# A change to a kernel

A Trainium2 kernel in Tile for eight cores. Each change is traced through the code before it is run; then its result is given, and at the end why.

## The inputs

From the reference program:

~~~python
kernel_name = 'mk_seq_postln_d1_jaxref_r2_810fc7'
_drawn_inputs = setup_float32
def setup_float32(seed: int=0):
    np.random.seed(seed)
    _w = jnp.asarray
    def _L0_attn_setup():
        import jax, jax.numpy as jnp
        import numpy as np
        NUM_HEADS = 16
        key = jax.random.key(0)
        kx, kq, kk, kv = jax.random.split(key, 4)
        N, S, D = (2, 2048, 512)
        scale = 1.0 / np.sqrt(D)
        x = jax.random.normal(kx, (N, S, D), dtype=jnp.float32)
        Wq = jax.random.normal(kq, (D, D), dtype=jnp.float32) * scale
        Wk = jax.random.normal(kk, (D, D), dtype=jnp.float32) * scale
        Wv = jax.random.normal(kv, (D, D), dtype=jnp.float32) * scale
        return {'x': x, 'Wq': Wq, 'Wk': Wk, 'Wv': Wv}
    _L0_attn_in = _L0_attn_setup()
    def _L0_ffn_setup():
        import jax, jax.numpy as jnp
        import numpy as np
        MAX_VAL = 100.0
        key = jax.random.key(0)
        k1, k2, k3 = jax.random.split(key, 3)
        B, S, D_IN, D_OUT = (4, 4096, 512, 512)
        x = jax.random.normal(k1, (B, S, D_IN), dtype=jnp.float32)
        weights = jax.random.normal(k2, (D_OUT, D_IN), dtype=jnp.float32)
        scale = jnp.ones((D_OUT,), dtype=jnp.float32)
        bias = jax.random.normal(k3, (D_OUT,), dtype=jnp.float32)
        return {'x': x, 'weights': weights, 'scale': scale, 'bias': bias}
    _L0_ffn_in = _L0_ffn_setup()
    _d = {'L0_attn_x': _L0_attn_in['x'], 'L0_attn_Wq': _L0_attn_in['Wq'], 'L0_attn_Wk': _L0_attn_in['Wk'], 'L0_attn_Wv': _L0_attn_in['Wv'], 'L0_ffn_weights': _L0_ffn_in['weights'], 'L0_ffn_scale': _L0_ffn_in['scale'], 'L0_ffn_bias': _L0_ffn_in['bias']}
    _x0 = _d['L0_attn_x']
    _d['L0_attn_x'] = jax.random.normal(jax.random.fold_in(jax.random.key(0), 1), (4, 2048, 512), dtype=_x0.dtype)
    del _x0
    return _d
def setup_float32(seed=0):
    import zlib
    import numpy as np
    out = dict(_drawn_inputs(seed))
    spreads = {'L0_ffn_scale': (1.0, 0.2)}
    factors = {}
    for name, (base, spread) in spreads.items():
        noise = np.random.default_rng([zlib.crc32(name.encode()), seed]).standard_normal(out[name].shape)
        drawn = base * np.exp(spread * noise) if base else spread * noise
        out[name] = jnp.asarray(drawn.astype(out[name].dtype))
    for name, factor in factors.items():
        out[name] = (out[name] * factor).astype(out[name].dtype)
    return out
def setup_inputs():
    return {k: jnp.asarray(v).astype(jnp.bfloat16) for k, v in setup_float32(0).items()}
~~~

## The kernel

This version passes the check below.

~~~python
from concourse import mybir, bass
N_CORES = 8
BLOCKS = [(0, 0, 512), (0, 512, 512), (1, 0, 512), (1, 512, 512), (2, 0, 512), (3, 0, 512),
          (2, 512, 512), (3, 512, 256), (3, 768, 256)]
RING = 32
def input_shard_spec():
    return {}
def kernel(tc, ins, outs):
    nc = tc.nc
    bf = mybir.dt.bfloat16
    f32 = mybir.dt.float32
    ACT = mybir.ActivationFunctionType
    ALU = mybir.AluOpType
    ET = mybir.EngineType
    PSUM = bass.MemoryType.PSUM
    x = ins["L0_attn_x"]
    Wq, Wk, Wv = ins["L0_attn_Wq"], ins["L0_attn_Wk"], ins["L0_attn_Wv"]
    Wf, fs, fb = ins["L0_ffn_weights"], ins["L0_ffn_scale"], ins["L0_ffn_bias"]
    out = outs[0]
    out_rows = out[:, :, :].rearrange("n s d -> (n s) d").rearrange("(r t p) d -> t p r d", r=8, p=128)
    scale = 1.0 / (32.0 ** 0.5)
    xf = x[:, :, :].rearrange("n s d -> (n s) d")
    pid = nc.sync.partition_id()
    own = nc.sync.snap(pid * 1024)
    oth = nc.sync.snap((pid // 2) * 2048 + ((pid + 1) % 2) * 1024)
    import contextlib
    with contextlib.ExitStack() as es:
        const = es.enter_context(tc.tile_pool(name="const", bufs=1))
        work = es.enter_context(tc.tile_pool(name="work", bufs=3))
        psS = es.enter_context(tc.tile_pool(name="psS", bufs=1, space=PSUM))
        psO = es.enter_context(tc.tile_pool(name="psO", bufs=1, space=PSUM))
        Wqk = const.tile([128, 8, 512], bf, name="Wqk")
        WqT, WkT = Wqk[:, 0:4, :], Wqk[:, 4:8, :]
        WvT = const.tile([128, 4, 512], bf, name="WvT")
        WfT = const.tile([128, 4, 512], bf, name="WfT")
        xTs = [const.tile([128, 8, 512], bf, name=f"xT{j}") for j in range(2)]
        xT = [xTs[j // 2][:, 4 * (j % 2):4 * (j % 2) + 4, :] for j in range(4)]
        KT = const.tile([128, 4, 2048], bf, name="KT")
        QT = const.tile([128, 4, 1024], bf, name="QT")
        V = const.tile([128, 16, 512], bf, name="V")
        ring = const.tile([128, RING, 512], bf, name="ring")
        xr = const.tile([128, 8, 512], bf, name="xr")
        w0 = [ring[:, 24 + i, :] for i in range(3)]
        scb = const.tile([128, 512], bf, name="scb")
        brow = const.tile([128, 512], bf, name="brow")
        orow = const.tile([128, 128], bf, name="orow")
        ident = const.tile([128, 128], bf, name="ident")
        sel = const.tile([128, 4], bf, name="sel")
        ones = const.tile([128, 32], bf, name="ones")
        mhalf = const.tile([128, 4], f32, name="mhalf")
        nc.scalar.preload_act_table_set("natural_log_exp_and_others")
        nc.sync.dma_start(out=w0[0], in_=Wk[0:128, :])
        nc.sync.dma_start(out=w0[1], in_=Wq[0:128, :])
        nc.sync.dma_start(out=xr[:, 0:4, :], in_=xf[bass.ds(own, 512), :].rearrange("(t p) d -> p t d", p=128))
        nc.sync.dma_start(out=w0[2], in_=Wv[0:128, :])
        def load_wT(dst, src, r0, r1):
            for c in range(4):
                nc.sync.dma_start_transpose(dst[:, c, r0:r1], src[r0:r1, c * 128:(c + 1) * 128])
        def load_xT(ck):
            base = own if ck < 2 else oth
            for c in range(4):
                nc.sync.dma_start_transpose(xT[ck][:, c, :],
                                            xf[bass.ds(base + (ck % 2) * 512, 512), c * 128:(c + 1) * 128])
        load_xT(1)
        load_xT(2)
        load_xT(3)
        load_wT(WqT, Wq, 128, 512)
        load_wT(WkT, Wk, 128, 512)
        load_wT(WvT, Wv, 128, 512)
        load_wT(WfT, Wf, 0, 512)
        nc.sync.dma_start(out=xr[:, 4:8, :], in_=xf[bass.ds(own + 512, 512), :].rearrange("(t p) d -> p t d", p=128))
        warm = const.tile([128, 256], bf, name="warm")
        nc.vector.memset(warm[:], 0.0)
        nc.gpsimd.memset(ident[:], 0.0)
        nc.gpsimd.affine_select(out=ident[:], in_=ident[:], compare_op=ALU.not_equal, fill=1.0,
                                base=0, pattern=[[-1, 128]], channel_multiplier=1)
        nc.vector.memset(ones[:], 1.0)
        nc.vector.memset(mhalf[:], -0.5)
        nc.gpsimd.memset(sel[:], 0.0)
        nc.gpsimd.affine_select(out=sel[:], in_=sel[:], compare_op=ALU.not_equal, fill=1.0,
                                base=0, pattern=[[-32, 4]], channel_multiplier=1)
        nc.vector.memset(brow[:], 0.0)
        nc.vector.memset(orow[:], 0.0)
        nc.vector.memset(orow[0:1, :], 1.0)
        nc.gpsimd.dma_start(out=brow[0:1, :], in_=fb[:].rearrange("(a d) -> a d", a=1))
        nc.gpsimd.dma_start(out=scb[:], in_=fs[:].rearrange("(a d) -> a d", a=1).to_broadcast([128, 512]))
        def misc(shape=(128, 512)):
            return psO.tile(list(shape), f32, name="misc", tag="misc")
        late = []
        def later(fn):
            late.append(fn)
        def run_late():
            while late:
                late.pop(0)()
        def proj_K(g, ck, ps=None):
            p = ps if ps is not None else misc()
            for c in range(4):
                nc.tensor.matmul(p[:, :], lhsT=WkT[:, c, g * 128:(g + 1) * 128], rhs=xT[ck][:, c, :],
                                 start=(c == 0), stop=(c == 3))
            later(lambda: nc.vector.tensor_copy(KT[:, g, ck * 512:(ck + 1) * 512], p[:, :]))
        def proj_Q(g, j, act=False, ps=None):
            p = ps if ps is not None else misc()
            for c in range(4):
                nc.tensor.matmul(p[:, :], lhsT=WqT[:, c, g * 128:(g + 1) * 128], rhs=xT[j][:, c, :],
                                 start=(c == 0), stop=(c == 3))
            if act:
                nc.scalar.copy(QT[:, g, j * 512:(j + 1) * 512], p[:, :])
            else:
                later(lambda: nc.vector.tensor_copy(QT[:, g, j * 512:(j + 1) * 512], p[:, :]))
        def proj_V(g, ck):
            p = misc((128, 4, 128))
            for i in range(4):
                for c in range(4):
                    nc.tensor.matmul(p[:, i, :], lhsT=xT[ck][:, c, i * 128:(i + 1) * 128],
                                     rhs=WvT[:, c, g * 128:(g + 1) * 128],
                                     start=(c == 0), stop=(c == 3), skip_group_check=True)
            later(lambda: nc.vector.tensor_copy(V[:, ck * 4:(ck + 1) * 4, g * 128:(g + 1) * 128], p[:]))
        def prep_ffn(c):
            t = work.tile([128, 512], bf, name="wsgn", tag="wsgn")
            nc.vector.tensor_scalar(t[:], WfT[:, c, :], scalar1=0.0, scalar2=2.0, op0=ALU.is_ge, op1=ALU.mult)
            nc.vector.scalar_tensor_tensor(WfT[:, c, :], t[:], -1.0, scb[:], op0=ALU.add, op1=ALU.mult)
        units = []
        ustart = []
        for bi, (g, q0, qn) in enumerate(BLOCKS):
            m = 512 // qn
            ustart.append(len(units))
            for kg in range(16 // m):
                for h in range(4):
                    units.append((bi, g, kg, h, q0, qn, m))
        ustart.append(len(units))
        n_units = len(units)
        chunks = []
        s = 0
        sz = 3
        while s < n_units:
            e = min(s + sz, n_units)
            chunks.append((s, e))
            s = e
            sz = 5 - sz
        S_tiles = {}
        pvt = {}
        def emit_S(ci):
            s, e = chunks[ci]
            big = ci % 2 == 0
            t = psS.tile([128, 3 if big else 2, 512], f32, name="SA" if big else "SB", tag="SA" if big else "SB")
            S_tiles[ci] = t
            mm = max(units[u][6] for u in range(s, e))
            for k in range(mm):
                for u in range(s, e):
                    bi, g, kg, h, q0, qn, m = units[u]
                    if k >= m:
                        continue
                    kt = kg * m + k
                    nc.tensor.matmul(t[:, u - s, k * qn:(k + 1) * qn],
                                     lhsT=KT[32 * h:32 * h + 32, g, kt * 128:(kt + 1) * 128],
                                     rhs=QT[32 * h:32 * h + 32, g, q0:q0 + qn],
                                     start=True, stop=True, skip_group_check=True)
        def emit_exp(ci):
            s, e = chunks[ci]
            t = S_tiles.pop(ci)
            a = s
            while a < e:
                b = min(e, (a // RING + 1) * RING)
                nc.scalar.activation(ring[:, a % RING:a % RING + (b - a), :], t[:, a - s:b - s, :], ACT.Exp, scale=scale)
                a = b
        def emit_PV(s, e):
            for u in range(s, e):
                bi, g, kg, h, q0, qn, m = units[u]
                if kg == 0 and h == 0:
                    pvt[bi] = (psO.tile([128, 512], f32, name="pv", tag="pv"),
                                    psO.tile([128, 512], f32, name="sm", tag="sm"))
            mm = max(units[u][6] for u in range(s, e))
            for k in range(mm):
                for u in range(s, e):
                    bi, g, kg, h, q0, qn, m = units[u]
                    if k >= m:
                        continue
                    kt = kg * m + k
                    pv = pvt[bi][0]
                    nc.tensor.matmul(pv[32 * h:32 * h + 32, 0:qn],
                                     lhsT=V[:, kt, g * 128 + h * 32:g * 128 + h * 32 + 32],
                                     rhs=ring[:, u % RING, k * qn:(k + 1) * qn],
                                     start=(kt == 0), stop=(kt == 15), skip_group_check=True)
        def emit_add(o):
            bi, g, kg, h, q0, qn, m = units[o * 8]
            r0 = (o * 8) % RING
            pa = work.tile([128, 2048], bf, name="pa", tag="pa", bufs=2)
            if m == 1:
                nc.vector.tensor_tensor(pa[:].rearrange("p (a b) -> p a b", a=4), ring[:, r0:r0 + 4, :],
                                        ring[:, r0 + 4:r0 + 8, :], op=ALU.add)
            else:
                nc.vector.tensor_tensor(pa[:].rearrange("p (a b) -> p a b", a=8), ring[:, r0:r0 + 8, 0:256],
                                        ring[:, r0:r0 + 8, 256:512], op=ALU.add)
            return pa
        def emit_sum(o, pa):
            bi, g, kg, h, q0, qn, m = units[o * 8]
            sm = pvt[bi][1]
            n_o = (16 // m) * 4 // 8
            oo = o - ustart[bi] // 8
            if m == 1:
                todo = [[pa[:, hh * 512:(hh + 1) * 512] for hh in range(4)]]
            else:
                parts = 256 // qn
                todo = []
                for a in range(2):
                    for k in range(parts):
                        todo.append([pa[:, (a * 4 + hh) * 256 + k * qn:(a * 4 + hh) * 256 + (k + 1) * qn] for hh in range(4)])
            for i, row in enumerate(todo):
                for hh in range(4):
                    nc.tensor.matmul(sm[32 * hh:32 * hh + 32, 0:qn], lhsT=ones[:], rhs=row[hh],
                                     start=(oo == 0 and i == 0), stop=(oo == n_o - 1 and i == len(todo) - 1),
                                     skip_group_check=True)
        def group_evac(bi, g, q0, qn, act=False):
            pv, sm = pvt.pop(bi)
            aT = work.tile([128, 512], bf, name="aT", tag="aT", bufs=2)
            sT = work.tile([128, 512], bf, name="sT", tag="sT", bufs=2)
            nc.vector.tensor_copy(sT[:, 0:qn], sm[:, 0:qn])
            if act:
                nc.scalar.copy(aT[:, 0:qn], pv[:, 0:qn])
            else:
                nc.vector.tensor_copy(aT[:, 0:qn], pv[:, 0:qn])
            return aT, sT
        def group_rows(bi, g, q0, qn, aT, sT, alloc=misc):
            nt = qn // 128
            p = alloc((128, 4, 4))
            for t in range(nt):
                nc.tensor.matmul(p[:, t, :], lhsT=sT[:, t * 128:(t + 1) * 128], rhs=sel[:], start=True, stop=True,
                                 skip_group_check=True)
            rc = work.tile([128, 4, 4], f32, name="rc", tag="rc")
            later(lambda: nc.vector.reciprocal(rc[:, 0:nt, :], p[:, 0:nt, :]))
            return rc
        def group_rows2(bi, g, q0, qn, aT, rc, alloc=misc):
            nt = qn // 128
            p = alloc((128, 4, 128))
            for t in range(nt):
                nc.tensor.matmul(p[:, t, :], lhsT=aT[:, t * 128:(t + 1) * 128], rhs=ident[:], start=True, stop=True,
                                 skip_group_check=True)
            t0 = q0 // 128
            def fin():
                an = work.tile([128, 4, 128], f32, name="an", tag="an", bufs=2)
                nc.vector.tensor_tensor(an[:, 0:nt, :].rearrange("p t (h e) -> p t h e", h=4),
                                        p[:, 0:nt, :].rearrange("p t (h e) -> p t h e", h=4),
                                        rc[:, 0:nt, :].unsqueeze(3).to_broadcast([128, nt, 4, 32]), op=ALU.mult)
                eng = nc.vector if bi == len(BLOCKS) - 1 else nc.gpsimd
                eng.tensor_tensor(out=xr[:, t0:t0 + nt, g * 128:(g + 1) * 128], in0=an[:, 0:nt, :],
                                  in1=xr[:, t0:t0 + nt, g * 128:(g + 1) * 128], op=ALU.add)
            later(fin)
        def ln_stats(src, tag):
            nt = len(src)
            mv = work.tile([128, 4, 2], f32, name="mv" + tag, tag="mv" + tag)
            for t in range(nt):
                st = work.tile([128, 6], f32, name="st", tag="st")
                nc.vector.bn_stats(st[:], src[t])
                nc.vector.bn_aggr(mv[:, t, :], st[:])
            rs = work.tile([128, 4], f32, name="rs" + tag, tag="rs" + tag)
            nc.gpsimd.tensor_scalar(rs[:, 0:nt], mv[:, 0:nt, 1], scalar1=1e-5, scalar2=None, op0=ALU.add)
            nc.gpsimd.tensor_tensor(out=rs[:, 0:nt], in0=rs[:, 0:nt], in1=mhalf[:, 0:nt], op=ALU.pow)
            return mv, rs
        def ln_apply(dst, src, mv, rs, t, eng):
            eng.tensor_scalar(dst, src, scalar1=mv[:, t, 0:1], scalar2=rs[:, t:t + 1],
                                    op0=ALU.subtract, op1=ALU.mult)
        evs = [xTs[0], xTs[1], Wqk] + [const.tile([128, 8, 512], bf, name=f"ev{t}") for t in range(5)]
        evs = [evs[3], evs[4], evs[5], evs[6], evs[7], evs[0], evs[1], evs[2]]
        hb = {}
        hT = {}
        h2 = {}
        l1 = {}
        l2 = {}
        def ln1_stats(t):
            l1[t] = ln_stats([xr[:, t, :]], "a")
        def ln1_apply(t, eng):
            hb[t] = work.tile([128, 512], bf, name="hb", tag="hb", bufs=4)
            ln_apply(hb[t][:], xr[:, t, :], *l1.pop(t), 0, eng)
        def h_tr(t, alloc=misc, act=False):
            p = alloc((128, 4, 128))
            for c in range(4):
                nc.tensor.matmul(p[:, c, :], lhsT=hb[t][:, c * 128:(c + 1) * 128], rhs=ident[:], start=True, stop=True,
                                 skip_group_check=True)
            hT[t] = work.tile([128, 4, 128], bf, name="hT", tag="hT", bufs=2)
            if act:
                nc.scalar.copy(hT[t][:], p[:, :, :])
            else:
                later(lambda: nc.vector.tensor_copy(hT[t][:], p[:, :, :]))
        def ffn(t, alloc=misc, eng=None):
            p = alloc((128, 512))
            for c in range(4):
                nc.tensor.matmul(p[:, :], lhsT=hT[t][:, c, :], rhs=WfT[:, c, :], start=(c == 0), stop=False)
            nc.tensor.matmul(p[:, :], lhsT=orow[:], rhs=brow[:], start=False, stop=True)
            def fin():
                y = work.tile([128, 512], f32, name="y", tag="y", bufs=2)
                nc.vector.tensor_scalar(y[:], p[:, :], scalar1=100.0, scalar2=-100.0, op0=ALU.min, op1=ALU.max)
                h2[t] = work.tile([128, 512], f32, name="h2", tag="h2", bufs=3)
                (eng or nc.gpsimd).tensor_tensor(out=h2[t][:], in0=y[:], in1=hb[t][:], op=ALU.add)
            later(fin)
        def ln2_stats(t):
            l2[t] = ln_stats([h2[t][:]], "b")
        ccs = {}
        def open_cc():
            cm = tc.collective(replica_groups=[list(range(8))], shared_outs=[e[:] for e in evs], sems=8)
            ccs["cc"] = es.enter_context(cm)
        def send(t, eng):
            cc = ccs["cc"]
            fo = work.tile([128, 512], bf, name="fo", tag="fo", bufs=3)
            ln_apply(fo[:], h2[t][:], *l2.pop(t), 0, eng)
            inc = cc.remote_dma_broadcast_einops(evs[t][:], fo[:], remote_sem=cc.sems[t], repeat="R p f -> S p R f")
            cc.wait_inc(cc.sems[t], inc, acquire=[evs[t][:]])
            nc.sync.dma_start(out=out_rows[t], in_=evs[t][:])
        fill = []
        def at(it, fn):
            fill.append((it, len(fill), fn))
        def run_fill(it, n=100):
            fill.sort(key=lambda z: (z[0], z[1]))
            while fill and n and fill[0][0] <= it:
                fill.pop(0)[2]()
                n -= 1
        def bank(i):
            if i < 3:
                return psS.tile([128, 3, 512], f32, name="SA", tag="SA")
            return psS.tile([128, 2, 512], f32, name="SB", tag="SB")
        with tc.manual_schedule(engines={ET.PE, ET.Activation, ET.DVE}):
            def po(tag):
                return psO.tile([128, 512], f32, name=tag, tag=tag)
            wm = po("misc")
            for i in range(22):
                nc.tensor.matmul(wm[:, 0:256], lhsT=warm[:, 0:128], rhs=warm[:, 0:256], start=True, stop=True,
                                 skip_group_check=True)
            def tr4(ps, srcs):
                for i, sr in enumerate(srcs):
                    nc.tensor.matmul(ps[:, i * 128:(i + 1) * 128], lhsT=sr, rhs=ident[:],
                                     start=True, stop=True, skip_group_check=True)
            def as4(ps):
                return ps.rearrange("p (c d) -> p c d", c=4)
            p = po("pv")
            tr4(p, [w0[0][:, c * 128:(c + 1) * 128] for c in range(4)])
            nc.vector.tensor_copy(WkT[:, :, 0:128], as4(p[:]))
            p = po("sm")
            tr4(p, [w0[1][:, c * 128:(c + 1) * 128] for c in range(4)])
            nc.scalar.copy(WqT[:, :, 0:128], as4(p[:]))
            spots = [bank(0)[:, 0, :], bank(3)[:, 0, :], po("misc"), po("pv")]
            for c in range(4):
                tr4(spots[c], [xr[:, t, c * 128:(c + 1) * 128] for t in range(4)])
                if c % 2 == 0:
                    nc.vector.tensor_copy(xT[0][:, c, :], spots[c][:, :])
                else:
                    nc.scalar.copy(xT[0][:, c, :], spots[c][:, :])
            proj_K(0, 0, ps=po("sm"))
            run_late()
            proj_Q(0, 0, act=True, ps=bank(3)[:, 0, :])
            def wv0():
                m0 = misc()
                tr4(m0, [w0[2][:, c * 128:(c + 1) * 128] for c in range(4)])
                nc.vector.tensor_copy(WvT[:, :, 0:128], as4(m0[:]))
            at(0, wv0)
            at(0, lambda: proj_V(0, 0))
            for i, fn in enumerate([lambda: proj_K(0, 1), lambda: proj_V(0, 1), lambda: proj_K(0, 2),
                                    lambda: proj_V(0, 2), lambda: proj_K(0, 3), lambda: proj_V(0, 3),
                                    lambda: proj_Q(0, 1)]):
                at([1, 3, 4, 6, 7, 9, 11][i], fn)
            first = {1: 2, 2: 4, 3: 5}
            second = {1: 3, 2: 6, 3: 7}
            order = []
            for g in range(1, 4):
                u0 = ustart[first[g]]
                order.append((u0 / 5 - 3, lambda g=g: proj_Q(g, 0)))
                order.append((min(ustart[second[g]] / 5 - 3, 72), lambda g=g: proj_Q(g, 1)))
                for ck in range(4):
                    order.append(((u0 + 16 * ck) / 5 - 2.5, lambda g=g, ck=ck: proj_K(g, ck)))
                    order.append(((u0 + 16 * ck) / 5 - 1.5, lambda g=g, ck=ck: proj_V(g, ck)))
            order.sort(key=lambda z: z[0])
            slot = 10.0 ** 9
            for dl, fn in reversed(order):
                slot = min(slot - 1.5, dl)
                at(int(slot), fn)
            for c in range(4):
                at(66 + 2 * c, lambda c=c: later(lambda: prep_ffn(c)))
            at(78, open_cc)
            def tail(st):
                while fill:
                    run_fill(fill[0][0])
                    run_late()
                g, q0, qn = BLOCKS[-1]
                cnt = [0]
                def alloc(shape):
                    cnt[0] += 1
                    tg = ["pv", "sm", "misc", "SA", "SB"][cnt[0] % 5]
                    if tg == "SA":
                        p = bank(0)[:, 0, :]
                    elif tg == "SB":
                        p = bank(3)[:, 0, :]
                    else:
                        p = po(tg)
                    if len(shape) == 3:
                        n = shape[1] * shape[2]
                        return p[:, 0:n].rearrange("p (a b) -> p a b", a=shape[1])
                    return p
                bi = len(BLOCKS) - 1
                rc = group_rows(bi, g, q0, qn, st["a"], st["s"], alloc)
                run_late()
                group_rows2(bi, g, q0, qn, st["a"], rc, alloc)
                run_late()
                ts = list(range(q0 // 128, (q0 + qn) // 128))
                for fn in (ln1_stats, lambda t: ln1_apply(t, nc.vector), lambda t: h_tr(t, alloc, True),
                           lambda t: ffn(t, alloc, nc.vector), ln2_stats, lambda t: send(t, nc.vector)):
                    for t in ts:
                        fn(t)
                        run_late()
            n_it = (len(chunks) + 1) // 2
            next_pv = 0
            gi = 0
            pas = []
            it = 0
            while gi < len(BLOCKS) or fill:
                if 2 * it < len(chunks):
                    emit_S(2 * it)
                    emit_exp(2 * it)
                run_fill(it)
                if 2 * it + 1 < len(chunks):
                    emit_S(2 * it + 1)
                    emit_exp(2 * it + 1)
                if it > 0 and gi < len(BLOCKS):
                    for o in pas:
                        emit_sum(*o)
                    pas = []
                    if next_pv == ustart[gi + 1]:
                        g, q0, qn = BLOCKS[gi]
                        st = {}
                        st["a"], st["s"] = group_evac(gi, g, q0, qn, act=gi == len(BLOCKS) - 1)
                        def r1(bi=gi, g=g, q0=q0, qn=qn, st=st):
                            st["r"] = group_rows(bi, g, q0, qn, st["a"], st["s"])
                        def r2(bi=gi, g=g, q0=q0, qn=qn, st=st):
                            group_rows2(bi, g, q0, qn, st["a"], st["r"])
                        if gi == len(BLOCKS) - 1:
                            gi += 1
                            tail(st)
                            break
                        at(it + 1, r1)
                        at(it + 2, r2)
                        if g == 3:
                            t0, nt = q0 // 128, qn // 128
                            step = 4 if nt == 4 else 1
                            for t in range(nt):
                                b = it + 3 + step * t
                                at(b, lambda t=t0 + t: later(lambda: (ln1_stats(t), ln1_apply(t, nc.gpsimd))))
                                at(b + 2, lambda t=t0 + t: h_tr(t))
                                at(b + 3, lambda t=t0 + t: ffn(t))
                                at(b + 4, lambda t=t0 + t: later(lambda: (ln2_stats(t), send(t, nc.gpsimd))))
                        gi += 1
                    else:
                        avail = chunks[min(2 * it - 1, len(chunks) - 1)][1]
                        e = min(avail // 4 * 4, ustart[gi + 1])
                        if e > next_pv:
                            emit_PV(next_pv, e)
                        for o in range(next_pv // 8, e // 8):
                            pas.append((o, emit_add(o)))
                        next_pv = e
                run_late()
                it += 1
~~~

## The check

Each version is built for the chip and then run in the instruction-level simulator with its race detector on. The run must end, and the outputs must be finite and agree with the reference within bounds. A version can fail by a data race, a semaphore race, a deadlock, NaN or inf, wrong values, a read of memory that it has not written, or a refusal by the build. The simulator fills memory that was never written with NaN and refuses most reads of bytes that still belong to an earlier tile. Tile gives a tile its slot at its first write; tiles of one tag take their slots in the order in which the code first writes them, while other ready work may be reordered; a deadlock over slots is found when the kernel is built.

## Change 1, to the kernel above

~~~diff
--- before.py
+++ after.py
@@ -437,13 +437,14 @@
                         at(it + 2, r2)
                         if g == 3:
                             t0, nt = q0 // 128, qn // 128
-                            step = 4 if nt == 4 else 1
                             for t in range(nt):
-                                b = it + 3 + step * t
-                                at(b, lambda t=t0 + t: later(lambda: (ln1_stats(t), ln1_apply(t, nc.gpsimd))))
+                                b = it + 5 + 4 * t
+                                at(b, lambda t=t0 + t: later(lambda: ln1_stats(t)))
+                                at(b + 1, lambda t=t0 + t: ln1_apply(t, nc.vector))
                                 at(b + 2, lambda t=t0 + t: h_tr(t))
                                 at(b + 3, lambda t=t0 + t: ffn(t))
-                                at(b + 4, lambda t=t0 + t: later(lambda: (ln2_stats(t), send(t, nc.gpsimd))))
+                                at(b + 5, lambda t=t0 + t: later(lambda: ln2_stats(t)))
+                                at(b + 6, lambda t=t0 + t: send(t, nc.vector))
                         gi += 1
                     else:
                         avail = chunks[min(2 * it - 1, len(chunks) - 1)][1]
~~~

### Trace

1. The diff has one hunk, in the `if g == 3:` branch.
 - `step` goes, and `b = it + 3 + step * t` becomes `b = it + 5 + 4 * t`, also for the 256-wide block.
 - `ln1_stats` stays deferred at b. `ln1_apply` moves to b+1, runs directly and uses DVE. It touches `mva`, `rsa`, `hb`.
 - `h_tr` stays at b+2 and `ffn` at b+3 (`misc`, `hT`, `h2`), now relative to a later b.
 - `ln2_stats` is deferred at b+5. `send` runs directly at b+6 on DVE (`mvb`, `rsb`, `fo`, `cc.sems[t]`).

2. Iteration numbers. Seven blocks of 64 units and two of 32 give `ustart` = 0, 64, 128, 192, 256, 320, 384, 448, 480, 512. Chunks alternate 3 and 2, so there are 205, the last being 510..512. At iteration `it`, `avail` = 5·it.
 - Block 5 reaches 384 at it=77 and is evacuated at 78.
 - Block 6 reaches 448 at 90 and is evacuated at 91.
 - Block 7 reaches 480 at 96 and is evacuated at 97.
 - Block 8 has 508 at 102 and 512 at 103 (index min(205, 204)). Its evacuation and `tail(st)` fall in it=104.

3. First trip, block 5, t=0: b=83. Stats go out in `run_late` of 83, apply at 84, `h_tr` at 85, `ffn` at 86, `ln2_stats` at 88, `send` at 89. Is the collective open by then? `at(78, open_cc)` runs in `run_fill(78)`, well before 89. Is `xr` complete for tokens 0-3? Block 5's r2 runs at 80, and its `fin` goes out in that iteration's `run_late`. Blocks 0, 2 and 4 lie earlier.

4. Middle trip, t=3: b=95, `h_tr` at 97, `ffn` at 98, `send` at 101. The `hT` copy deferred in 97 is emitted by the `run_late()` that ends iteration 97, before `ffn` at 98. Every consumer here is at least one full iteration behind its deferred producer, so the order holds. Trips four iterations apart overlap by at most two tokens, inside `hb` 4, `h2` 3, `fo` 3 and `mv`/`rs` 3.

5. Operands of the moved instructions: `ln_apply` on `nc.vector` takes SBUF `xr` or `h2`, with [128,1] fp32 scalars from `mv` and `rs`. The Trainium skill's VectorE page allows two pointer scalars of one dtype, and both are fp32. Tile supplies the wait on GpSimd's `pow`. This is legal.

6. Last trips, block 7, evacuated at it=97: r1 at 98, r2 at 99.
 - Token 4: b=102, apply 103, `h_tr` 104, `ffn` 105, `ln2_stats` 107, `send` 108.
 - Token 5: b=106, running to 112.
 
 The tail begins inside iteration 104, between `h_tr(4)` and `ffn(4)`. Does a `run_late` separate the two?

7. In iteration 104, `run_fill(104)` calls `h_tr(4)`. It writes a `misc` tile with PE, creates `hT[4]`, and queues `later(lambda: nc.vector.tensor_copy(hT[t][:], p[:, :, :]))`. The code then runs `emit_sum`, `group_evac` and `tail(st)`; the iteration's `run_late()` lies below and is never reached, because of `break`. The tail opens with `while fill: run_fill(fill[0][0])`, followed only then by `run_late()`. `fill[0][0]` is 105, so `ffn(4)` is emitted while the copy still sits in `late`. Its matmuls take `lhsT=hT[t][:, c, :]` from a tile nothing has written.

8. What follows from that order? `ffn(4)` takes `alloc=misc`, a new tile of tag `misc` in a `bufs=1` pool. Its first matmul needs the slot of `h_tr(4)`'s tile. That tile is released only after all its accessors, the deferred copy included. The copy is traced after the matmuls and writes `hT[4]`, which they read, so it must wait for them as a write after a read. The matmul waits for the slot, the slot for the copy, the copy for the matmul. No reordering opens the ring. `hT[4]` also has no slot at that read, because its first write is the same copy.

9. Token 5 in the tail: `ln1_stats(5)` at 106 is flushed by the loop's `run_late` before `ln1_apply(5)` at 107. `h_tr(5)` at 108 is flushed before `ffn(5)` at 109. `ln2_stats(5)` at 111 precedes `send(5)` at 112. These are sound; only the 104/105 boundary breaks.

10. Weighing: the misordered pair is fixed by the unrolled counts, so it occurs on every schedule. It is at root a read before the write. Were the kernel to reach the simulator, the read would meet bytes that still belong to an earlier `hT` tile. The slot cycle through `misc` comes earlier, when slots are assigned at build. The forecast is a deadlock found by the build, with the early read of `hT[4]` as the nearest alternative.

Verdict before the run: it deadlocks (chance of passing: 3 in 100).

### Result

The version deadlocked.

~~~text
concourse.bass_interp.DeadlockException: Deadlock detected!
Tile misc_3019 (needed by I-3020, InstMatmult from kernel.py::287) is waiting for a slot of tag 'misc' (without tag= or offset=, a tile's tag is its name) of pool 'psO' (bufs=1); all of that tag's slots are held by misc_3001.
If the tiles on a line above must be live at the same time, raise bufs= for their tag or give some of them another tag.
Core 0, ins I-3021, InstMatmult from kernel.py::287 deadlocked waiting for instruction I-3020, InstMatmult from kernel.py::287 to start in instruction I-3021
Core 0, ins I-3022, InstMatmult from kernel.py::287 deadlocked waiting for instruction I-3021, InstMatmult from kernel.py::287 to start in instruction I-3022
Core 0, ins I-3024, InstMatmult from kernel.py::288 deadlocked waiting for instruction I-3023, InstMatmult from kernel.py::287 to start in instruction I-3024
Core 0, ins I-3025, InstTensorCopy from kernel.py::283 deadlocked waiting for instruction I-3020, InstMatmult from kernel.py::287 to complete in instruction I-3025
Core 0, ins I-3025, InstTensorCopy from kernel.py::283 deadlocked waiting for instruction I-3021, InstMatmult from kernel.py::287 to complete in instruction I-3025
Core 0, ins I-3027, InstTensorScalarPtr from kernel.py::291 deadlocked waiting for instruction I-3024, InstMatmult from kernel.py::288 to complete in instruction I-3027
Core 0, ins I-3027, InstTensorScalarPtr from kernel.py::291 deadlocked waiting for instructio
~~~

## Trying a fix

Steps 7 and 8 found it: I-3020, `ffn(4)`'s matmul, needs misc_3019, misc_3001 is `h_tr(4)`'s tile, and copy I-3025 waits for I-3020. The message is cut after I-3027. The tail can flush `late` before its first `run_fill`, whichever filler iteration 104 leaves.

~~~diff
--- before.py
+++ after.py
@@ -376,4 +376,5 @@
             at(78, open_cc)
             def tail(st):
+                run_late()
                 while fill:
                     run_fill(fill[0][0])
~~~

The copy into `hT[4]` now precedes `ffn(4)`, so misc_3001 can be released and the matmul reads written bytes. On DVE the copy follows `group_evac`, whose sums PE has already been given, so no new ring forms. Later tail batches each end in `run_late()`, and `hb`, `hT` and `h2` hold at most two tokens there. The remaining risk is a hidden fault in the DVE sends at 89 to 112. Chance of passing: 90 in 100.

The patched version passed the check.

The run confirms that a flush at the head of `tail` clears the ring, and the DVE sends at 89 to 112 hid no second fault from the check; the patched version was not run on a chip. The patch cures the fault: the copy into `hT[4]` is traced before `ffn(4)`. It adds no order beyond that pair's need, keeps the whole change, and leaves no other printed place to mend.

## Why change 1 failed

Work left in `late` has to be traced before anything that reads its result. The loop guarantees this between iterations with its closing `run_late()`, but `break` skips that one in 104. Asking for the slot that such work frees before the work is traced is not a fault by itself: before the change, `ffn(4)` and `h_tr(5)` both took a `misc` tile in iteration 103 ahead of one flush. It closes a ring only when the deferred work waits for the taker, directly or through other work, as the copy into `hT[4]` waits for I-3020 directly. Before the change, block 7 had step 1: `h_tr` fell at 102 and 103 and `ffn` at 103 and 104, so each pair had a reached `run_late()` between its halves.

On a chip. The build stops while the instructions are being ordered, so no program exists and nothing reaches a chip.

The trace in hindsight. The forecast was right, and for the right cause. Steps 6 to 8 decided it, and the counts of steps 2 and 6 hold: evacuations at 78, 91, 97 and 104, and b=102 for token 4. The result settles step 10's doubt: the deadlock is met before any read of `hT[4]`. The pass of the patched version, which adds only one flush, bears out steps 3, 4 and 9 as well: the earlier tokens and token 5 needed no mending.

To carry over. When a change shifts iteration offsets of work split into an immediate part and a deferred part, place each producer and consumer pair against the iteration that leaves the loop early, and check that a flush is reached between them, above all where a `bufs=1` tag links the two.
